# A change to a kernel

A Trainium2 kernel in raw Bass. Each change is traced through the code before it is run; then its result is given, and at the end why.

## The inputs

From the reference program:

~~~python
kernel_name = 'mk_conv_preact_d4_conv_nchw2048_r4_3a6150'
~~~

The reference program's inputs, by name, type and shape:

~~~text
x: float32 [4, 512, 16, 16]
L0_conv_w1: float32 [64, 512]
L0_conv_b1: float32 [64]
L0_conv_w2: float32 [64, 512]
L0_conv_b2: float32 [64]
L0_conv_w3: float32 [512, 512]
L0_conv_b3: float32 [512]
L0_conv_alpha: float32 [1]
L1_conv_conv_w: float32 [512, 512, 1, 9]
L1_conv_conv_b: float32 [512]
L1_conv_prelu_a: float32 []
L2_conv_w1: float32 [64, 512]
L2_conv_b1: float32 [64]
L2_conv_w2: float32 [64, 512]
L2_conv_b2: float32 [64]
L2_conv_w3: float32 [512, 512]
L2_conv_b3: float32 [512]
L2_conv_alpha: float32 [1]
L3_conv_W: float32 [512, 512, 9, 1]
L3_conv_b: float32 [512]
~~~

## The kernel

This version passes the check below. Parts that the changes do not touch are left out, as marked.

~~~python
from contextlib import ExitStack
import concourse.bass as bass
from concourse import mybir
from concourse.alu_op_type import AluOpType as ALU
F32 = mybir.dt.float32
BF16 = mybir.dt.bfloat16
ACT = mybir.ActivationFunctionType
AX_X = mybir.AxisListType.X
P = 128
N = 4
C = 512
K = C // P
T = 16
POS = T * T
PC = POS // P
D = C // 8
G = 32
CG = C // G
COLS = N * T
NC = N * K
EPS = 1e-5
B12_0, B3_0, AL_0, CB_1, PA_1, B12_2, B3_2, AL_2, CB_3, NPAR = 0, 1, 5, 6, 10, 11, 12, 16, 17, 21
SETS = 2
WARM_STATS = [9, 6, 12, 6]
# ... lines 25 to 36 stand in the diff
        self.mean = sem(f"mean_summed{l}")
        self.vadd = sem(f"set_variances_ready{l}")
        self.var = sem(f"var_summed{l}")
        self.gvar = sem(f"gvar_ready{l}")
        self.rstd = sem(f"rstd_ready{l}")
        self.neg = sem(f"mean_negated{l}")
        self.done = sem(f"norm_ready{l}")
class AttentionSems:
    def __init__(self, sem, l):
        self.xn_ready = sem(f"xn_ready{l}")
        self.xnT_mm = sem(f"xnT_mm{l}")
        self.xnT_copied = sem(f"xnT_copied{l}")
        self.e_mm = sem(f"e_mm{l}")
        self.e_ready = sem(f"e_ready{l}")
        self.a_mm = sem(f"a_mm{l}")
        self.r_ready = sem(f"r_ready{l}")
        self.s_mm = sem(f"s_mm{l}")
        self.nmx_ready = sem(f"nmx_ready{l}")
        self.exp_done = sem(f"exp_done{l}")
        self.p_ready = sem(f"p_ready{l}")
        self.pt_mm = sem(f"pt_mm{l}")
        self.pt_copied = sem(f"pt_copied{l}")
        self.o_mm = sem(f"o_mm{l}")
        self.rx_done = sem(f"rx_done{l}")
        self.x_done = sem(f"x_done{l}")
# ... lines 62 to 73 stand in the diff
        self.result = sem(f"last_strip_done{l}")
def preact_stack(nc, a):
    with ExitStack() as ctx:
        def sb(name, shape, dt=F32):
# ... lines 78 to 87 stand in the diff
        gavg = sb("gavg", [P, P])
        w12 = {l: sb(f"w12_{l}", [P, K, 2 * D]) for l in (0, 2)}
        w3 = {l: sb(f"w3_{l}", [P, K, C]) for l in (0, 2)}
        wc = {l: sb(f"wc_{l}", [P, K, C]) for l in (1, 3)}
        xw = sb("xw", [P, T, K, COLS])
        xh = sb("xh", [P, T, K, COLS])
        st = sb("st", [P, NC, SETS, 3])
        svar = sb("svar", [P, NC, SETS])
        dev = sb("dev", [P, NC, SETS])
        dev2 = sb("dev2", [P, NC, SETS])
        vadd = sb("vadd", [P, NC, SETS])
# ... lines 99 to 107 stand in the diff
        xnT = sb("xnT", [P, PC, C])
        e1 = sb("e1", [2 * D, POS])
        e2 = sb("e2", [2 * D, POS])
        prob = sb("prob", [P, PC, POS])
        probT = sb("probT", [P, PC, POS])
        mx = sb("mx", [P, PC])
        nmx = sb("nmx", [P, PC])
        rsum = sb("rsum", [P, PC])
        rrec = sb("rrec", [P, PC])
        rel = sb("rel", [P, K, POS])
# ... lines 118 to 129 stand in the diff
        s_small = sem("small_loaded")
        s_w12 = {l: sem(f"w12_loaded{l}") for l in (0, 2)}
# ... lines 132 to 137 stand in the diff
        att = {l: AttentionSems(sem, l) for l in (0, 2)}
        scan = {l: ScanSems(sem, l) for l in (1, 3)}
        s_dve = sem("vector_chain")
        image_rows = {0: xw, 2: xh}
# ... lines 142 to 148 stand in the diff
            first = K if l in (0, 2) else NC - K
            return [(0, first), (first, NC)]
        def images(engine, image):
            image(0, 0, first=True)
            with engine.Fori(0, (N - 2) // 2) as pair:
                image(pair * 2 + 1, 1)
                image(pair * 2 + 2, 0)
            image(N - 1, 1, last=True)
        def o_bank(m):
            return bank[(4, 4, 5, 6)[m]][:, (0, POS, 0, 0)[m]:(POS, 2 * POS, POS, POS)[m]]
        block = ctx.enter_context(nc.Block())
        @block.sync
        def _(sp):
            sp.dma_start(x0[:, 0, 0:K // 2], a["x"][:, 0, 0:K // 2]).then_inc(s_half[0], 16)
            sp.dma_start(gavg[:], a["gavg"]).then_inc(s_gavg, 16)
            sp.dma_start(par[:], a["par"]).then_inc(s_small, 16)
            sp.dma_start(ident[:], a["ident"]).then_inc(s_small, 16)
            sp.dma_start(w3[0][:], a["w3_0"]).then_inc(s_w3[0], 16)
            for n in range(1, N):
                sp.dma_start(x0[:, n], a["x"][:, n]).then_inc(s_x[n], 16)
            sp.dma_start(wc[1][:], a["wc1"]).then_inc(s_wc[1], 16)
            sp.dma_start(w12[2][:], a["w12_2"]).then_inc(s_w12[2], 16)
            sp.dma_start(w3[2][:], a["w3_2"]).then_inc(s_w3[2], 16)
            sp.dma_start(wc[3][:], a["wc3"]).then_inc(s_wc[3], 16)
            with sp.Fori(0, T - 1) as i:
                t = i * -1 + (T - 1)
# ... lines 175 to 181 stand in the diff
        @block.tensor
        def _(pe):
            def keep_warm(count):
                for _ in range(count):
                    nc.tensor.matmul(bank[7], zeros[:, 0:P], zeros[:], start=True, stop=True)
            def group_means(l, r):
                s = norm[l]
                c0, c1 = norm_rounds(l)[r]
                pe.wait_ge(s.stats, c1)
                if l == 0 and r == 0:
                    pe.wait_ge(s_gavg, 16)
                nc.tensor.matmul(bank[4][:, 0:(c1 - c0) * SETS], gavg[:], st[:, c0:c1, :, 1],
                                 start=True, stop=True).then_inc(s.mean, 1)
            def group_variances(l, r):
                s = norm[l]
                c0, c1 = norm_rounds(l)[r]
                pe.wait_ge(s.vadd, r + 1)
                nc.tensor.matmul(bank[5][:, 0:(c1 - c0) * SETS], gavg[:], vadd[:, c0:c1],
                                 start=True, stop=True).then_inc(s.var, 1)
            def attention(l):
                s = att[l]
                pe.wait_ge(s_w12[l], 16)
                def relu_branch(xn_s, m, done):
                    for k in range(K):
                        mm = nc.tensor.matmul(bank[2 + m // 2][:, m % 2 * POS:(m % 2 + 1) * POS],
                                              w3[l][:, k, m * P:(m + 1) * P], xn_s[:, k],
                                              start=(k == 0), stop=(k == K - 1))
                    if done:
                        mm.then_inc(s.a_mm, 1)
                if l == 0:
                    pe.wait_ge(s_small, 32)
                def image(n, h, first=False, last=False):
                    for k in range(K):
                        pe.wait_ge(s.xn_ready, n * K + k + 1)
                        mm = nc.tensor.matmul(bank[1][:, 0:POS], w12[l][:, k], xn[h][:, k],
                                              start=(k == 0), stop=(k == K - 1))
                    mm.then_inc(s.e_mm, 1)
                    if not first:
                        pe.wait_ge(s.x_done, n * K)
                    for pc in range(PC):
                        for k in range(K):
                            mm = nc.tensor.transpose(bank[6 + pc][:, k * P:(k + 1) * P],
                                                     xn[h][:, k, pc * P:(pc + 1) * P], ident[:])
                        mm.then_inc(s.xnT_mm, 1)
                    if first:
# ... lines 227 to 229 left out
                    for ic in range(PC):
                        rows = slice(ic * D, (ic + 1) * D)
                        mm = nc.tensor.matmul(scores[:, ic * POS:(ic + 1) * POS],
                                              e1[rows, ic * P:(ic + 1) * P], e2[rows], start=True, stop=True)
                    mm.then_inc(s.s_mm, 1)
                    if first:
                        group_means(l, 1)
                    if last:
                        group_means(l + 1, 0)
                    relu_branch(xn[h], 1, True)
                    if first:
                        group_variances(l, 1)
                    if last:
# ... lines 243 to 245 left out
                    for jc in range(PC):
                        for ic in range(PC):
                            mm = nc.tensor.transpose(bank[1 - jc][:, ic * P:(ic + 1) * P],
                                                     prob[:, ic, jc * P:(jc + 1) * P], ident[:])
                        mm.then_inc(s.pt_mm, 1)
                    relu_branch(xn[h], 3, True)
                    pe.wait_ge(s.xnT_copied, (n + 1) * PC)
                    pe.wait_ge(s.pt_copied, (n + 1) * PC)
                    for m in range(K):
                        for jc in range(PC):
                            mm = nc.tensor.matmul(o_bank(m),
                                                  xnT[:, jc, m * P:(m + 1) * P], probT[:, jc],
                                                  start=(jc == 0), stop=(jc == PC - 1))
                        if m:
                            mm.then_inc(s.o_mm, 1)
# ... lines 261 to 289 stand in the diff
                keep_warm(WARM_MEANS[l])
                group_variances(l, r)
                keep_warm(WARM_VARIANCES[l])
            pe.wait_ge(s_zeros, 1)
            for l in range(0, 4, 2):
# ... lines 295 to 301 stand in the diff
            act.dma_start(w12[0][:], a["w12_0"]).then_inc(s_w12[0], 16)
            def attention(l, b12, b3):
                s = att[l]
                def image(n, h, first=False, last=False):
                    act.wait_ge(s.e_mm, n + 1)
                    for rows in (slice(0, D), slice(D, 2 * D)):
                        nc.scalar.activation(e1[rows], bank[1][0:D, 0:POS], ACT.Relu,
                                             bias=par[0:D, b12:b12 + 1]).then_inc(s.e_ready, 1)
                        nc.scalar.activation(e2[rows], bank[1][D:2 * D, 0:POS], ACT.Relu,
                                             bias=par[D:2 * D, b12:b12 + 1]).then_inc(s.e_ready, 1)
                    act.wait_ge(s.xnT_mm, n * PC + 1)
                    nc.scalar.copy(xnT[:, 0], bank[6]).then_inc(s.xnT_copied, 1)
                    act.wait_ge(s.nmx_ready, n + 1)
                    for ic in range(PC):
                        nc.scalar.activation(prob[:, ic], scores[:, ic * POS:(ic + 1) * POS], ACT.Exp,
                                             bias=nmx[:, ic:ic + 1], accum_out=rsum[:, ic:ic + 1])\
                            .then_inc(s.exp_done, 1)
                    def normalise_next():
                        act.wait_ge(norm[l].done, 2)
                        for k in range(K):
                            src, dst = image_in(l, n + 1)[:, k], xn[1 - h][:, k]
                            if l == 2:
                                dst = dst.rearrange("p (t j) -> p t j", t=T)
                            c = (n + 1) * K + k
                            nc.scalar.activation(dst, src, ACT.Identity, bias=nmr[:, bass.ds(c, 1)],
                                                 scale=rstd[:, bass.ds(c, 1)]).then_inc(s.xn_ready, 1)
                    for m in range(K):
                        if m == 0:
# ... lines 330 to 336 stand in the diff
                        nc.scalar.activation(rel[:, m], bank[2 + m // 2][:, m % 2 * POS:(m % 2 + 1) * POS],
                                             ACT.Relu, bias=par[:, b3 + m:b3 + m + 1]).then_inc(s.r_ready, 1)
                    if first:
                        normalise_next()
                    if last:
                        scan_inputs(l + 1, image_rows[l], 0, range(N - 1))
                images(act, image)
            def scan_inputs(l, xr, r, ns):
                act.wait_ge(scan[l].bias, r + 1)
                for n in ns:
                    for k in range(K):
                        c = n * K + k
# ... lines 349 to 359 stand in the diff
        def _(dve):
            chain = [0]
            def link(ins):
                chain[0] += 1
                ins.then_inc(s_dve, 1)
                dve.wait_ge(s_dve, chain[0])
            def column_stats(l, n, k, src):
                nc.vector.bn_stats(st[:, n * K + k].rearrange("p a b -> p (a b)"), src).then_inc(norm[l].stats, 1)
            def image_stats(l, n):
                for k in range(K):
                    if l == 0:
                        if n == 0 and k % (K // 2) == 0:
                            dve.wait_ge(s_half[k // (K // 2)], 16)
                        column_stats(0, n, k, x0[:, n, k])
                    else:
                        column_stats(2, n, k, xw[:, :, k, n * T:(n + 1) * T])
            def set_variances(l, r):
                s = norm[l]
                c0, c1 = norm_rounds(l)[r]
                dve.wait_ge(s.stats, c1)
                nc.vector.tensor_scalar(svar[:, c0:c1], st[:, c0:c1, :, 2], SETS / POS, EPS, ALU.mult, ALU.add)\
                    .then_inc(s_dve, 1)
                chain[0] += 1
                dve.wait_ge(s.mean, r + 1)
                link(nc.vector.reduce_sum(gmean[:, c0:c1], bank[4][:, 0:(c1 - c0) * SETS]
                                          .rearrange("p (c s) -> p c s", s=SETS), AX_X))
                link(nc.vector.tensor_tensor(dev[:, c0:c1], st[:, c0:c1, :, 1],
                                             gmean[:, c0:c1].unsqueeze(2).to_broadcast([P, c1 - c0, SETS]),
# ... lines 388 to 394 stand in the diff
                dve.wait_ge(s.var, r + 1)
                nc.vector.reduce_sum(gvar[:, c0:c1], bank[5][:, 0:(c1 - c0) * SETS]
                                     .rearrange("p (c s) -> p c s", s=SETS), AX_X).then_inc(s.gvar, 1)
            def normalise_first(l):
                dve.wait_ge(norm[l].done, 1)
                for k in range(K):
                    dst = xn[0][:, k]
                    if l == 2:
                        dst = dst.rearrange("p (t j) -> p t j", t=T)
                    nc.vector.tensor_scalar(dst, image_in(l, 0)[:, k], rstd[:, k:k + 1], nmr[:, k:k + 1],
                                            ALU.mult, ALU.add).then_inc(att[l].xn_ready, 1)
            def attention(l, alpha):
                s = att[l]
                def image(n, h, first=False, last=False):
                    dve.wait_ge(s.xnT_mm, n * PC + 2)
                    nc.vector.tensor_copy(xnT[:, 1], bank[7]).then_inc(s.xnT_copied, 1)
                    dve.wait_ge(s.s_mm, n + 1)
                    nc.vector.reduce_max(mx[:], scores.rearrange("p (c j) -> p c j", c=PC), AX_X)\
                        .then_inc(s.chain, 1)
                    dve.wait_ge(s.chain, n * 2 + 1)
                    nc.vector.tensor_scalar(nmx[:], mx[:], -1.0, None, ALU.mult).then_inc(s.nmx_ready, 1)
                    if first:
                        set_variances(l, 1)
                    if last:
                        set_variances(l + 1, 0)
                    dve.wait_ge(s.exp_done, (n + 1) * PC)
                    nc.vector.reciprocal(rrec[:], rsum[:]).then_inc(s.chain, 1)
# ... lines 422 to 428 stand in the diff
                    if last:
                        variances(l + 1, 0)
                    def add_residual(m):
# ... lines 432 to 443 stand in the diff
                        first_states(l + 1, image_rows[l])
                    for i, ms in enumerate(((0, 1), (2,), (3,))):
                        dve.wait_ge(s.o_mm, n * 3 + i + 1)
                        for m in ms:
# ... lines 448 to 454 stand in the diff
                images(dve, image)
            def first_states(l, xr):
                def strip(v):
                    return v[:, :, 0:(N - 1) * T].rearrange("p k (n j) -> p k n j", j=T)
                def wide(v):
                    return v[:, 0:(N - 1) * K].rearrange("p (n k) -> p k n", k=K).unsqueeze(3)\
                        .to_broadcast([P, K, N - 1, T])
                dve.wait_ge(norm[l].done, 1)
# ... lines 463 to 517 stand in the diff
                    for h in range(2):
                        step(i * 2 + 1 + h, i * 2 + 2 + h, 1 - h)
                dve.wait_ge(s.taken, T - 1)
                step(T - 1, T - 2, 1)
                with dve.Fori(0, (T - 4) // 2) as i:
                    last = i * -2 + (T - 3)
                    for h in range(2):
                        step(i * 2 + T + h, last + -h, h)
                step(2 * T - 4, 1, 0)
                step(2 * T - 3, 0, 1)
            def first_image(l):
                def stats(n):
                    if l == 0 and n:
                        dve.wait_ge(s_x[n], 16)
                    image_stats(l, n)
                stats(0)
                set_variances(l, 0)
                variances(l, 0)
                if l == 2:
                    stats(1)
# ... lines 538 to 585 stand in the diff
                pool.wait_ge(s.taken, 1)
                nc.gpsimd.tensor_tensor(inb[:, 0], inb[:, 0], xr[:, 0], ALU.add).then_inc(s.last_in, 1)
                with pool.Fori(0, (T - 2) // 2) as i:
                    for h in range(2):
                        t = i * 2 + 1 + h
                        for u in units:
                            pool.wait_ge(s.state[u], t + 1)
                        nc.gpsimd.tensor_tensor(inb[:, t], state[:, 1 - h], bias, ALU.add).then_inc(s.taken, 1)
                def add_state(j, t, h):
                    for u in units:
                        pool.wait_ge(s.state[u], j + 1)
                    nc.gpsimd.tensor_tensor(xr[:, t], xr[:, t], state[:, h], ALU.add).then_inc(s.taken, 1)
                add_state(T - 1, T - 1, 1)
                with pool.Fori(0, (T - 2) // 2) as i:
                    last = i * -2 + (T - 2)
                    for h in range(2):
# ... lines 602 to 612 stand in the diff
    from concourse.bass_utils import run_bass_kernel_spmd
    def col(v):
        return np.asarray(v).reshape(K, P).T
    def weight(w):
        w = np.asarray(w)
        return np.ascontiguousarray(w.T.reshape(K, P, w.shape[0]).transpose(1, 0, 2))
    def whole(v):
        return np.repeat(np.asarray(v).reshape(1, 1), P, axis=0)
    i = {k: np.asarray(v) for k, v in inputs.items()}
    par = np.concatenate(
        [np.concatenate([i["L0_conv_b1"], i["L0_conv_b2"]])[:, None], col(i["L0_conv_b3"]), whole(i["L0_conv_alpha"]),
         col(i["L1_conv_conv_b"]), whole(i["L1_conv_prelu_a"]),
# ... lines 625 to 627 left out
    arrays = {
        "x": np.ascontiguousarray(i["x"].reshape(N, K, P, T, T).transpose(2, 0, 1, 4, 3)).reshape(P, N, K, POS),
        "par": np.ascontiguousarray(par),
# ... lines 631 to 642 left out
    aps["out"] = nc.dram_tensor("result", (P, T, K, COLS), F32, kind="ExternalOutput").ap()
    preact_stack(nc, aps)
    r = run_bass_kernel_spmd(nc, [{f"in_{k}": v for k, v in arrays.items()}], core_ids=[0])
    out = r.results[0]["result"].reshape(P, T, K, N, T)
    return np.ascontiguousarray(out.transpose(3, 2, 0, 1, 4)).reshape(N, C, T, T)
~~~

## The check

Each version is built for the chip and then run in the instruction-level simulator with its race detector on. The run must end, and the outputs must be finite and agree with the reference within bounds. A version can fail by a data race, a semaphore race, a deadlock, NaN or inf, wrong values, a read of memory that it has not written, or a refusal by the build. The simulator fills memory that was never written with NaN and refuses most reads of bytes that still belong to an earlier tile.

## Change 1, to the kernel above

~~~diff
--- before.py
+++ after.py
@@ -25,12 +25,8 @@
 WARM_MEANS = [3, 3, 3, 3]
 WARM_VARIANCES = [11, 11, 9, 11]
 TILE = 64
-WIDTH = {1: 2, 3: 1}
-ORDER = {
-    1: [(0, 0), (0, 1), (1, 0), (1, 1), (0, 2), (1, 2), (2, 0), (2, 1), (3, 0), (3, 1),
-        (0, 3), (1, 3), (2, 2), (3, 2), (2, 3), (3, 3)],
-    3: [(0, 0), (0, 1), (0, 2), (1, 0), (1, 1), (2, 0), (2, 1), (3, 0), (3, 1),
-        (1, 2), (2, 2), (3, 2), (0, 3), (1, 3), (2, 3), (3, 3)]}
+ORDER = [(0, 0), (0, 1), (0, 2), (1, 0), (1, 1), (2, 0), (2, 1), (3, 0), (3, 1),
+         (1, 2), (2, 2), (3, 2), (0, 3), (1, 3), (2, 3), (3, 3)]
 class NormSems:
     def __init__(self, sem, l):
         self.stats = sem(f"stats_ready{l}")
@@ -62,12 +58,16 @@
         self.chain = sem(f"softmax_chain{l}")
 class ScanSems:
     def __init__(self, sem, l):
-        units = range(K // WIDTH[l])
+        units = range(K)
         self.scaled = sem(f"first_state_scaled{l}")
         self.bias = sem(f"input_bias{l}")
         self.inb = sem(f"inputs_ready{l}")
         self.y = [sem(f"products_done{l}_{u}") for u in units]
-        self.terms = [sem(f"low_lin_ready{l}_{u}") for u in units]
+        self.sloped = [sem(f"sloped_branch_ready{l}_{u}") for u in units]
+        self.summed = [sem(f"first_products_summed{l}_{u}") for u in units]
+        self.cleared = sem(f"banks_cleared{l}")
+        self.seeded = sem(f"inputs_in_banks{l}")
+        self.share = sem(f"input_share_ready{l}")
         self.state = [sem(f"state_ready{l}_{u}") for u in units]
         self.taken = sem(f"state_taken{l}")
         self.last_in = sem(f"last_input{l}")
@@ -78,10 +78,9 @@
             return ctx.enter_context(nc.sbuf_tensor(name, shape, dt))
         def sem(name):
             return ctx.enter_context(nc.semaphore(name))
-        pair01 = ctx.enter_context(nc.psum_tensor("banks01", [P, 2, 512], F32))
-        bank = [pair01[:, b] for b in range(2)] \
-            + [ctx.enter_context(nc.psum_tensor(f"bank{b}", [P, 512], F32))[:] for b in range(2, 8)]
-        scores = pair01.rearrange("p b c -> p (b c)")[:, 512 - POS:512 + POS]
+        banks = ctx.enter_context(nc.psum_tensor("banks", [P, 8, 512], F32))
+        bank = [banks[:, b] for b in range(8)]
+        scores = banks.rearrange("p b c -> p (b c)")[:, 512 - POS:512 + POS]
         x0 = sb("x0", [P, N, K, POS])
         par = sb("par", [P, NPAR])
         ident = sb("ident", [P, P])
@@ -99,9 +98,11 @@
         gmean = sb("gmean", [P, NC])
         gvar = sb("gvar", [P, NC])
         mhalf = sb("mhalf", [P, NC])
-        rstd = sb("rstd", [P, NC])
+        affine = sb("affine", [P, 2, NC])
+        rstd, nmr = affine[:, 0], affine[:, 1]
+        root = sb("root", [P, NC])
+        signed = sb("signed", [P, 2, NC])
         gneg = sb("gneg", [P, NC])
-        nmr = sb("nmr", [P, NC])
         zeros = sb("zeros", [P, 512], BF16)
         warm = sb("warm", [P, 1])
         xn = [sb(f"xn{s}", [P, K, POS]) for s in range(2)]
@@ -118,12 +119,16 @@
         rx = sb("rx", [P, K, POS])
         state = sb("state", [P, 2, K, COLS])
         inb = sb("inb", [P, T, K, COLS])
-        low = sb("low", [P, K, COLS])
-        lin = sb("lin", [P, K, COLS])
+        sloped = sb("sloped", [P, K, COLS])
+        share = sb("share", [P, 2, K, COLS])
         rest = sb("rest", [P, K, COLS])
         negb = sb("negb", [P, K])
         bmr = sb("bmr", [P, NC])
         oma = sb("oma", [P, 1])
+        sign = sb("sign", [P, 1])
+        signal = sb("signal", [P, 1])
+        signb = sb("signb", [P, K])
+        bent = sb("bent", [P, K])
         s_half = [sem(f"first_image_loaded{h}") for h in range(2)]
         s_x = [None] + [sem(f"x_loaded{n}") for n in range(1, N)]
         s_gavg = sem("gavg_loaded")
@@ -132,6 +137,7 @@
         s_w3 = {l: sem(f"w3_loaded{l}") for l in (0, 2)}
         s_wc = {l: sem(f"wc_loaded{l}") for l in (1, 3)}
         s_mhalf = sem("mhalf_set")
+        s_sign = sem("sign_set")
         s_zeros = sem("zeros_set")
         s_out = sem("out_stored")
         norm = [NormSems(sem, l) for l in range(4)]
@@ -142,7 +148,11 @@
         def image_in(l, n):
             if l == 0:
                 return x0[:, n]
-            return xw.rearrange("p w k (n h) -> p n k h w", n=N)[:, n]
+            return xw.rearrange("p w k (n h) -> p n k w h", n=N)[:, n]
+        def by_rows(l, v):
+            return v if l == 0 else v.rearrange("p (h w) -> p w h", w=T)
+        def in_order(l, v):
+            return v if l == 0 else v.rearrange("p (w h) -> p w h", h=T)
         def image_out(l, n):
             return image_rows[l].rearrange("p t k (n j) -> p n k t j", n=N)[:, n]
         def norm_rounds(l):
@@ -175,7 +185,7 @@
                 sp.wait_ge(scan[3].taken, i + T)
                 sp.dma_start(a["out"][:, t], xh[:, t]).then_inc(s_out, 16)
             for p in range(2):
-                sp.wait_ge(scan[3].result, (p + 1) * K // 2 // WIDTH[3])
+                sp.wait_ge(scan[3].result, (p + 1) * K // 2)
                 ks = slice(p * K // 2, (p + 1) * K // 2)
                 sp.dma_start(a["out"][:, 0, ks], xh[:, 0, ks]).then_inc(s_out, 16)
             sp.wait_ge(s_out, 16 * (T - 1 + 2))
@@ -261,29 +271,41 @@
                         if m == 1:
                             pe.wait_ge(s.r_ready, (n + 1) * K)
                 images(pe, image)
-            def scan_layer(l):
-                s, width = scan[l], WIDTH[l]
-                units = K // width
-                pe.wait_ge(s_wc[l], 16)
-                def step(q, h):
-                    seen = set()
-                    for j, (k, m) in enumerate(ORDER[l]):
-                        u, v = k // width, m // width
-                        first = all(o[1] // width != v for o in ORDER[l][:j])
-                        final = all(o[1] // width != v for o in ORDER[l][j + 1:])
-                        if u not in seen:
-                            pe.wait_ge(s.state[u], q + 1)
-                            seen.add(u)
-                        for c in range(0, P, TILE):
-                            mm = nc.tensor.matmul(
-                                bank[units * h + v][c:c + TILE, (m - v * width) * COLS:(m - v * width + 1) * COLS],
-                                wc[l][:, k, m * P + c:m * P + c + TILE], state[:, h, k],
-                                start=first, stop=final, skip_group_check=True)
-                        if final:
-                            mm.then_inc(s.y[v], 1)
+            def scan_step(l, q, h, seeded):
+                s = scan[l]
+                seen = set()
+                for j, (k, m) in enumerate(ORDER):
+                    first = all(o[1] != m for o in ORDER[:j])
+                    final = all(o[1] != m for o in ORDER[j + 1:])
+                    if seeded and j == 0:
+                        pe.wait_ge(s.seeded, q)
+                    if k not in seen:
+                        pe.wait_ge(s.state[k], q + 1)
+                        seen.add(k)
+                    for c in range(0, P, TILE):
+                        mm = nc.tensor.matmul(
+                            bank[K * h + m][c:c + TILE, 0:COLS], wc[l][:, k, m * P + c:m * P + c + TILE],
+                            state[:, h, k], start=first and not seeded, stop=final, skip_group_check=True)
+                    if final:
+                        mm.then_inc(s.y[m], 1)
+            def clear_banks():
+                pe.wait_ge(norm[1].gvar, 2)
+                for b in range(K, 2 * K):
+                    mm = nc.tensor.matmul(bank[b][:, 0:COLS], zeros[:, 0:P], zeros[:, 0:COLS],
+                                          start=True, stop=True, skip_group_check=True)
+                mm.then_inc(scan[1].cleared, 1)
+            def prelu_scan():
+                pe.wait_ge(s_wc[1], 16)
+                scan_step(1, 0, 0, False)
+                scan_step(1, 1, 1, True)
+                with pe.Fori(0, T - 2) as i:
+                    for h in range(2):
+                        scan_step(1, i * 2 + 2 + h, h, True)
+            def relu_scan():
+                pe.wait_ge(s_wc[3], 16)
                 with pe.Fori(0, T - 1) as i:
                     for h in range(2):
-                        step(i * 2 + h, h)
+                        scan_step(3, i * 2 + h, h, False)
             def critical_norm(l, r):
                 keep_warm(WARM_STATS[l])
                 group_means(l, r)
@@ -295,7 +317,11 @@
                 critical_norm(l, 0)
                 attention(l)
                 critical_norm(l + 1, 1)
-                scan_layer(l + 1)
+                if l == 0:
+                    clear_banks()
+                    prelu_scan()
+                else:
+                    relu_scan()
         @block.scalar
         def _(act):
             act.dma_start(x0[:, 0, K // 2:], a["x"][:, 0, K // 2:]).then_inc(s_half[1], 16)
@@ -330,7 +356,7 @@
                             act.wait_ge(s.a_mm, n * 2 + 1)
                         if m == 2:
                             act.wait_ge(s.pt_mm, n * PC + 1)
-                            nc.scalar.copy(probT[:, 0], bank[1][:, 0:POS]).then_inc(s.pt_copied, 1)
+                            nc.scalar.copy(by_rows(l, probT[:, 0]), in_order(l, bank[1][:, 0:POS])).then_inc(s.pt_copied, 1)
                             if not last and not first:
                                 normalise_next()
                             act.wait_ge(s.a_mm, n * 2 + 2)
@@ -349,11 +375,41 @@
                         nc.scalar.activation(inb[:, 1:, k, n * T:(n + 1) * T], xr[:, 1:, k, n * T:(n + 1) * T],
                                              ACT.Identity, bias=bmr[:, c:c + 1], scale=rstd[:, c:c + 1])\
                             .then_inc(scan[l].inb, 1)
+            def step_inputs(q, t, h):
+                s = scan[1]
+                if isinstance(q, int) and q == 1:
+                    act.wait_ge(s.cleared, 1)
+                elif not (isinstance(q, int) and q == 0):
+                    for k in range(K):
+                        act.wait_ge(s.state[k], q)
+                if not (isinstance(q, int) and q == 0):
+                    nc.scalar.copy(banks[:, K * h:K * h + K, 0:COLS], inb[:, t]).then_inc(s.seeded, 1)
+                nc.scalar.activation(share[:, h], inb[:, t], ACT.Identity, scale=oma[:, 0:1]).then_inc(s.share, 1)
+            def prelu_inputs():
+                s = scan[1]
+                act.wait_ge(s_sign, 1)
+                act.wait_ge(s.inb, NC)
+                step_inputs(0, 1, 0)
+                step_inputs(1, 2, 1)
+                with act.Fori(0, (T - 4) // 2) as i:
+                    for h in range(2):
+                        step_inputs(i * 2 + 2 + h, i * 2 + 3 + h, h)
+                step_inputs(T - 2, T - 1, 0)
+                act.wait_ge(s.taken, T - 1)
+                step_inputs(T - 1, T - 2, 1)
+                with act.Fori(0, (T - 4) // 2) as i:
+                    last = i * -2 + (T - 3)
+                    for h in range(2):
+                        step_inputs(i * 2 + T + h, last + -h, h)
+                step_inputs(2 * T - 4, 1, 0)
+                act.wait_ge(s.last_in, 1)
+                step_inputs(2 * T - 3, 0, 1)
             act.wait_ge(s_zeros, 1)
             nc.scalar.activation(warm[:], zeros[:, 0:1], ACT.Exp)
             act.wait_ge(s_small, 32)
             attention(0, B12_0, B3_0)
             scan_inputs(1, xw, 1, (N - 1,))
+            prelu_inputs()
             attention(2, B12_2, B3_2)
             scan_inputs(3, xh, 1, (N - 1,))
         @block.vector
@@ -388,7 +444,11 @@
                                              ALU.subtract))
                 link(nc.vector.tensor_tensor(dev2[:, c0:c1], dev[:, c0:c1], dev[:, c0:c1], ALU.mult))
                 nc.vector.tensor_tensor(vadd[:, c0:c1], svar[:, c0:c1], dev2[:, c0:c1], ALU.add).then_inc(s.vadd, 1)
-                nc.vector.tensor_scalar(gneg[:, c0:c1], gmean[:, c0:c1], -1.0, None, ALU.mult).then_inc(s.neg, 1)
+                if l == 2:
+                    nc.vector.tensor_scalar(signed[:, 1, c0:c1], gmean[:, c0:c1], sign[:, 0:1], -1.0, ALU.mult, ALU.mult)\
+                        .then_inc(s.neg, 1)
+                else:
+                    nc.vector.tensor_scalar(gneg[:, c0:c1], gmean[:, c0:c1], -1.0, None, ALU.mult).then_inc(s.neg, 1)
             def variances(l, r):
                 s = norm[l]
                 c0, c1 = norm_rounds(l)[r]
@@ -422,7 +482,7 @@
                     dve.wait_ge(s.chain, n * 2 + 2)
                     for ic in range(PC):
                         nc.vector.tensor_scalar(prob[:, ic], prob[:, ic], rrec[:, ic:ic + 1],
-                                                par[:, alpha:alpha + 1], ALU.mult, ALU.mult)\
+                                                alpha, ALU.mult, ALU.mult)\
                             .then_inc(s.p_ready, 1)
                     if first:
                         variances(l, 1)
@@ -432,12 +492,16 @@
                         dve.wait_ge(s.r_ready, n * K + m + 1)
                         dst, r, x = rx[:, m], rel[:, m], image_in(l, n)[:, m]
                         if l == 2:
-                            dst, r = (v.rearrange("p (t j) -> p t j", t=T) for v in (dst, r))
-                        nc.vector.tensor_tensor(dst, r, x, ALU.add).then_inc(s.rx_done, 1)
+                            dst, r = by_rows(l, dst), r.rearrange("p (w h) -> p w h", h=T)
+                        if l == 2:
+                            nc.vector.scalar_tensor_tensor(dst, x, sign[:, 0:1], r, ALU.mult, ALU.add)\
+                                .then_inc(s.rx_done, 1)
+                        else:
+                            nc.vector.tensor_tensor(dst, r, x, ALU.add).then_inc(s.rx_done, 1)
                     add_residual(0)
                     add_residual(1)
                     dve.wait_ge(s.pt_mm, n * PC + 2)
-                    nc.vector.tensor_copy(probT[:, 1], bank[0][:, 0:POS]).then_inc(s.pt_copied, 1)
+                    nc.vector.tensor_copy(by_rows(l, probT[:, 1]), in_order(l, bank[0][:, 0:POS])).then_inc(s.pt_copied, 1)
                     add_residual(2)
                     add_residual(3)
                     if last:
@@ -448,7 +512,11 @@
                             dve.wait_ge(s.rx_done, n * K + m + 1)
                             o, r = (v.rearrange("p (t j) -> p t j", t=T)
                                     for v in (o_bank(m), rx[:, m]))
-                            nc.vector.tensor_tensor(image_out(l, n)[:, m], o, r, ALU.add).then_inc(s.x_done, 1)
+                            if l == 0:
+                                nc.vector.scalar_tensor_tensor(image_out(l, n)[:, m], r, sign[:, 0:1], o,
+                                                               ALU.mult, ALU.add).then_inc(s.x_done, 1)
+                            else:
+                                nc.vector.tensor_tensor(image_out(l, n)[:, m], o, r, ALU.add).then_inc(s.x_done, 1)
                         for m in ms:
                             dve.wait_ge(s.x_done, n * K + m + 1)
                             column_stats(l + 1, n, m, image_out(l, n)[:, m])
@@ -463,55 +531,69 @@
                 nc.vector.tensor_tensor(strip(rest), strip(xr[:, 0]), wide(rstd), ALU.mult).then_inc(scan[l].scaled, 1)
                 dve.wait_ge(scan[l].scaled, 1)
                 nc.vector.tensor_tensor(strip(state[:, 0]), strip(rest), wide(nmr), ALU.add)
-            def scan_layer(l, xr, cb):
+            def scan_layer(l, xr):
                 s = scan[l]
-                nc.vector.tensor_scalar(negb[:], par[:, cb:cb + K], -1.0, None, ALU.mult).then_inc(s_dve, 1)
-                chain[0] += 1
-                width = WIDTH[l]
-                units = K // width
-                def chunks(u):
-                    return slice(u * width, (u + 1) * width)
+                if l == 3:
+                    nc.vector.tensor_scalar(negb[:], par[:, CB_3:CB_3 + K], -1.0, None, ALU.mult).then_inc(s_dve, 1)
+                    chain[0] += 1
                 dve.wait_ge(norm[l].done, 2)
                 for k in range(K):
                     c = (N - 1) * K + k
                     mm = nc.vector.tensor_scalar(state[:, 0, k, (N - 1) * T:], xr[:, 0, k, (N - 1) * T:],
                                                  rstd[:, c:c + 1], nmr[:, c:c + 1], ALU.mult, ALU.add)
-                    if (k + 1) % width == 0:
-                        mm.then_inc(s.state[k // width], 1)
-                def product(u, h):
-                    return bank[units * h + u][:, 0:width * COLS].rearrange("p (m c) -> p m c", m=width)
+                    mm.then_inc(s.state[k], 1)
+                def product(k, h):
+                    return bank[K * h + k][:, 0:COLS]
                 def is_last(q):
                     return isinstance(q, int) and q == 2 * T - 3
                 def new_state(q, h):
                     return xr[:, 0] if is_last(q) else state[:, 1 - h]
-                def relu_state(q, t, h, u):
-                    dve.wait_ge(s.y[u], q + 1)
-                    nc.vector.scalar_tensor_tensor(new_state(q, h)[:, u], product(u, h)[:, 0], negb[:, u:u + 1],
-                                                   inb[:, t, u], ALU.max, ALU.add)\
-                        .then_inc(s.result if is_last(q) else s.state[u], 1)
-                def prelu_low(q, t, h, u):
-                    dve.wait_ge(s.y[u], q + 1)
-                    nc.vector.tensor_tensor(low[:, chunks(u)], product(u, h),
-                                            negb[:, chunks(u)].unsqueeze(2).to_broadcast([P, width, COLS]),
-                                            ALU.max).then_inc(s.terms[u], 1)
-                def prelu_lin(q, t, h, u):
-                    nc.vector.scalar_tensor_tensor(lin[:, chunks(u)], product(u, h), par[:, PA_1:PA_1 + 1],
-                                                   inb[:, t, chunks(u)], ALU.mult, ALU.add)\
-                        .then_inc(s.terms[u], 1)
-                def prelu_state(q, t, h, u):
-                    dve.wait_ge(s.terms[u], q * 2 + 2)
-                    nc.vector.scalar_tensor_tensor(new_state(q, h)[:, chunks(u)], low[:, chunks(u)], oma[:, 0:1],
-                                                   lin[:, chunks(u)], ALU.mult, ALU.add)\
-                        .then_inc(s.result if is_last(q) else s.state[u], 1)
-                stages = [(stage, u) for u in range(units)
-                          for stage in {1: (prelu_low, prelu_lin, prelu_state), 3: (relu_state,)}[l]]
+                def relu_state(q, t, h, k):
+                    dve.wait_ge(s.y[k], q + 1)
+                    nc.vector.scalar_tensor_tensor(new_state(q, h)[:, k], product(k, h), negb[:, k:k + 1],
+                                                   inb[:, t, k], ALU.max, ALU.add)\
+                        .then_inc(s.result if is_last(q) else s.state[k], 1)
+                def summed(q, k, h):
+                    return rest[:, k] if isinstance(q, int) and q == 0 else product(k, h)
+                def prelu_sum(q, t, h, k):
+                    dve.wait_ge(s.y[k], q + 1)
+                    nc.vector.tensor_tensor(rest[:, k], product(k, h), inb[:, t, k], ALU.add).then_inc(s.summed[k], 1)
+                def prelu_sloped(q, t, h, k):
+                    if isinstance(q, int) and q == 0:
+                        dve.wait_ge(s.summed[k], 1)
+                    else:
+                        dve.wait_ge(s.y[k], q + 1)
+                    nc.vector.scalar_tensor_tensor(sloped[:, k], summed(q, k, h), par[:, PA_1:PA_1 + 1],
+                                                   share[:, h, k], ALU.mult, ALU.add).then_inc(s.sloped[k], 1)
+                def prelu_state(q, t, h, k):
+                    dve.wait_ge(s.sloped[k], q + 1)
+                    nc.vector.scalar_tensor_tensor(new_state(q, h)[:, k], sloped[:, k], bent[:, k:k + 1],
+                                                   summed(q, k, h), ALU.add, ALU.max)\
+                        .then_inc(s.result if is_last(q) else s.state[k], 1)
+                def relu_step(q, t, h):
+                    for k in range(K):
+                        relu_state(q, t, h, k)
+                def prelu_step(q, t, h):
+                    dve.wait_ge(s.share, q + 1)
+                    if isinstance(q, int) and q == 0:
+                        for k in range(K):
+                            prelu_sum(q, t, h, k)
+                    prelu_sloped(q, t, h, 0)
+                    prelu_sloped(q, t, h, 1)
+                    prelu_state(q, t, h, 0)
+                    prelu_state(q, t, h, 1)
+                    for k in range(2, K):
+                        prelu_sloped(q, t, h, k)
+                        prelu_state(q, t, h, k)
                 def step(q, t, h):
                     if not (isinstance(q, int) and q == 0):
                         dve.wait_ge(s.taken, q)
                     if is_last(q):
                         dve.wait_ge(s.last_in, 1)
-                    for stage, u in stages:
-                        stage(q, t, h, u)
+                    if l == 1:
+                        prelu_step(q, t, h)
+                    else:
+                        relu_step(q, t, h)
                 dve.wait_ge(s.inb, NC)
                 step(0, 1, 0)
                 with dve.Fori(0, (T - 2) // 2) as i:
@@ -538,48 +620,70 @@
                 normalise_first(l)
                 for n in range(1 if l == 0 else 2, N):
                     stats(n)
+            def prelu_constants():
+                slope = par[:, PA_1:PA_1 + 1]
+                nc.vector.tensor_scalar(oma[:], slope, -1.0, 1.0, ALU.mult, ALU.add).then_inc(s_dve, 1)
+                nc.vector.tensor_scalar(sign[:], slope, 1.0, 2.0, ALU.is_le, ALU.mult).then_inc(s_dve, 1)
+                chain[0] += 1
+                chain[0] += 1
+                dve.wait_ge(s_dve, chain[0])
+                link(nc.vector.tensor_scalar(sign[:], sign[:], -1.0, None, ALU.add))
+                nc.vector.tensor_scalar(signal[:], par[:, AL_0:AL_0 + 1], sign[:, 0:1], None, ALU.mult)\
+                    .then_inc(s_dve, 1)
+                chain[0] += 1
+                nc.vector.tensor_copy(signed[:, 0], sign[:, 0:1].to_broadcast([P, NC])).then_inc(s_dve, 1)
+                chain[0] += 1
+                link(nc.vector.tensor_scalar(signb[:], par[:, CB_1:CB_1 + K], sign[:, 0:1], None, ALU.mult))
+                nc.vector.tensor_scalar(bent[:], signb[:], oma[:, 0:1], -1.0, ALU.mult, ALU.mult).then_inc(s_sign, 1)
+                dve.wait_ge(s_sign, 1)
             nc.vector.memset(zeros[:], 0.0).then_inc(s_zeros, 1)
             nc.vector.memset(mhalf[:], -0.5).then_inc(s_mhalf, 1)
             first_image(0)
             dve.wait_ge(s_small, 32)
-            nc.vector.tensor_scalar(oma[:], par[:, PA_1:PA_1 + 1], -1.0, 1.0, ALU.mult, ALU.add)\
-                .then_inc(s_mhalf, 1)
-            attention(0, AL_0)
+            prelu_constants()
+            attention(0, signal[:, 0:1])
             set_variances(1, 1)
             variances(1, 1)
-            scan_layer(1, xw, CB_1)
+            scan_layer(1, xw)
             dve.wait_ge(scan[1].taken, 2 * T - 2)
-            dve.wait_ge(scan[1].result, K // WIDTH[1])
+            dve.wait_ge(scan[1].result, K)
             first_image(2)
-            attention(2, AL_2)
+            attention(2, par[:, AL_2:AL_2 + 1])
             set_variances(3, 1)
             variances(3, 1)
-            scan_layer(3, xh, CB_3)
+            scan_layer(3, xh)
         @block.gpsimd
         def _(pool):
+            def layer_bias(l):
+                return signb[:] if l == 1 else par[:, CB_3:CB_3 + K]
             def input_bias(l, r, c0, c1):
-                cb = CB_1 if l == 1 else CB_3
                 pool.wait_ge(norm[l].done, r + 1)
                 nc.gpsimd.tensor_tensor(bmr[:, c0:c1].rearrange("p (n k) -> p n k", k=K),
                                         nmr[:, c0:c1].rearrange("p (n k) -> p n k", k=K),
-                                        par[:, cb:cb + K].unsqueeze(1).to_broadcast([P, (c1 - c0) // K, K]), ALU.add)\
+                                        layer_bias(l).unsqueeze(1).to_broadcast([P, (c1 - c0) // K, K]), ALU.add)\
                     .then_inc(scan[l].bias, 1)
             def inverse_std(l):
                 s = norm[l]
                 for r, (c0, c1) in enumerate(norm_rounds(l)):
                     pool.wait_ge(s.gvar, r + 1)
-                    nc.gpsimd.tensor_tensor(rstd[:, c0:c1], gvar[:, c0:c1], mhalf[:, c0:c1], ALU.pow)\
+                    plain = root if l == 2 else rstd
+                    nc.gpsimd.tensor_tensor(plain[:, c0:c1], gvar[:, c0:c1], mhalf[:, c0:c1], ALU.pow)\
                         .then_inc(s.rstd, 1)
                     pool.wait_ge(s.neg, r + 1)
                     pool.wait_ge(s.rstd, r + 1)
-                    nc.gpsimd.tensor_tensor(nmr[:, c0:c1], gneg[:, c0:c1], rstd[:, c0:c1], ALU.mult)\
-                        .then_inc(s.done, 1)
+                    if l == 2:
+                        nc.gpsimd.tensor_tensor(affine[:, :, c0:c1], signed[:, :, c0:c1],
+                                                root[:, c0:c1].unsqueeze(1).to_broadcast([P, 2, c1 - c0]), ALU.mult)\
+                            .then_inc(s.done, 1)
+                    else:
+                        nc.gpsimd.tensor_tensor(nmr[:, c0:c1], gneg[:, c0:c1], rstd[:, c0:c1], ALU.mult)\
+                            .then_inc(s.done, 1)
                     if l in scan:
                         input_bias(l, r, c0, c1)
-            def scan_layer(l, xr, cb):
+            def scan_layer(l, xr):
                 s = scan[l]
-                units = range(K // WIDTH[l])
-                bias = par[:, cb:cb + K].unsqueeze(2).to_broadcast([P, K, COLS])
+                units = range(K)
+                bias = layer_bias(l).unsqueeze(2).to_broadcast([P, K, COLS])
                 for u in units:
                     pool.wait_ge(s.state[u], 1)
                 nc.gpsimd.tensor_tensor(inb[:, 0], state[:, 0], bias, ALU.add).then_inc(s.taken, 1)
@@ -602,11 +706,12 @@
                         add_state(i * 2 + T + h, last + -h, h)
             pool.wait_ge(s_mhalf, 1)
             inverse_std(0)
+            pool.wait_ge(s_sign, 1)
             inverse_std(1)
-            scan_layer(1, xw, CB_1)
+            scan_layer(1, xw)
             inverse_std(2)
             inverse_std(3)
-            scan_layer(3, xh, CB_3)
+            scan_layer(3, xh)
 def kernel(**inputs):
     import numpy as np
     import concourse.bacc as bacc
~~~

### Trace

1. Hunks in order.
 - Constants: `WIDTH` goes and one `ORDER` serves both scans.
 - `ScanSems`: K units; `terms` becomes `sloped`, `summed`, `cleared`, `seeded` and `share`.
 - PSUM: one `banks` tensor [P, 8, 512].
 - SBUF: `affine` (holding rstd and nmr), `root`, `signed`, `sloped`, `share`, `sign`, `signal`, `signb`, `bent`; semaphore `s_sign`.
 - `image_in`, `by_rows`, `in_order`: layer 2 positions in (w h) order.
 - SP: `result` count.
 - PE: `scan_step`, `clear_banks`, `prelu_scan`, `relu_scan`; main loop.
 - ACT: reordered probT copy, `step_inputs`, `prelu_inputs`.
 - DVE: sign in the norm and residual, new PReLU stages, `prelu_constants`.
 - Pool: sign in `inverse_std`, `layer_bias`, extra wait.

2. Arithmetic. With X = p + inb and inb = x + b, `prelu_sloped` gives aX + (1-a)inb = ap + inb. Adding `bent` = -(1-a)b gives a(p+b) + x. The max with X = (p+b) + x is PReLU for a <= 1. For a > 1 everything carries sign -1, and the max of the negated terms is the negated min, which is right. Layer 0 emits sign·image through `signal` and `sign` times r. Layer 2 undoes it with rstd = sign·root, nmr = -sign·mean·root and `scalar_tensor_tensor(dst, x, sign[:, 0:1], r...)`. Consistent.

3. Position order in layer 2. xn is now (w h); prob rows and columns are both (w h). `by_rows(l, probT[:, 0])` stores the i axis as (h w), and rx is also stored (h w) from rel (w h) and x [w, h]. o therefore comes out (h w), as `image_out` needs. Closed.

4. `prelu_constants`. oma and sign are both waited through `chain[0]` before the in-place -1, which is linked. signal, signed and signb follow, and the link after signb covers them. bent increments `s_sign`, which DVE, ACT and Pool wait for. `signed[:, 1]` is guarded by `s.neg`, and root by `s.rstd`. The old increment of `s_mhalf` for oma is gone; Pool's printed wait is for 1, met by the memset. Closed.

5. Seeding and the written bits. Do start=False matmuls add onto ACT's seed? The Trainium skill's PSUM page says ACT writes leave the bits alone and matmul writes set them. Banks 0-3: `scan_step(1, 0, 0, False)` has start=True on the first matmul of each m, for both 64-partition halves, setting columns 0:64. Banks 4-7: `clear_banks` does the same with zeros over 128 partitions, and ACT waits `s.cleared`. No later start touches those banks inside the scan. Accumulation works.

6. Step counts. PE: q=0, 1, then `Fori(0, T - 2)` gives 2..29. ACT: 0, 1, 2..13, 14, 15, 16..27, 28, 29 with t = 1, 2, 3..14, 15, 14, 13..2, 1, 0, equal to the DVE list. `seeded` reaches q at step q, matching `pe.wait_ge(s.seeded, q)`. `share` reaches q+1. ACT at q=2 waits state[k] >= 2, which DVE step 0 supplies; at q=29 it waits 29, which step 27 supplies. No cycle appears.

7. Reuse within the scan. ACT reseeds the banks of step q after every state[k] >= q, so DVE step q-2 has read both the banks and `share[:, h]`. Pool overwrites inb[:, t] after state >= t+1, which follows DVE step t-1, which waited `share` >= t and so follows ACT's reads. ACT at q=15 waits `taken` >= 15, so inb[14] is written; at q=29 it waits `last_in`. `state[:, 1-h]` is written after y of step q, so PE's reads in step q-1 are over. Each DVE operation has only one PSUM tensor input. Closed.

8. Entry to the scan. Banks 4 and 5 are read by DVE in the layer 1 norm; `pe.wait_ge(norm[1].gvar, 2)` comes after both reads. Bank 7's earlier writers are PE itself. The last xnT copies out of banks 6 and 7 were waited through `xnT_copied`. Closed.

9. Exit from the scan. The old layer 1 used `bank[units * h + v]` with units = 2, so banks 0-3 only. Now `bank[K * h + m]` at h=1, m=3 is bank 7. Who else writes bank 7? `nc.tensor.matmul(bank[7], zeros[:, 0:P], zeros[:], start=True, stop=True)` in `keep_warm`. After `prelu_scan()` with l == 0, the PE loop goes to l = 2 and calls `critical_norm(2, 0)`, whose first line is `keep_warm(WARM_STATS[l])`: 12 matmuls over all 512 columns of bank 7.
 Is there a wait between the last matmul of q=29 and these? The end of `scan_step` is `mm.then_inc(s.y[m], 1)`; the loop ends, the `for` line is followed directly by `critical_norm(l, 0)`, and `keep_warm` contains no wait. The first wait is in `group_means`, on `s.stats`, after the writes.

10. DVE at q=29 (h=1) for k=3 waits `dve.wait_ge(s.y[k], q + 1)`, that is y[3] >= 30, set by PE's last scan matmul. It then runs `prelu_sloped` reading `product(3, 1)` = bank 7 columns 0:64, and `prelu_state` reading the same again after the `sloped` wait. PE already overwrites these columns with zeros at that time. DVE's increment of `s.result` is waited only by DVE (`dve.wait_ge(scan[1].result, K)`), and reaches PE only through layer 2's stats, behind the keep-warm matmuls. So a PE write and DVE reads of the same bytes, in one bank and the same quadrants, are unordered. The skill's PSUM page also names such simultaneous access a bank collision.

11. Other places. In layer 3 the h=1 banks also include 7, but no keep-warm follows. Bank 4 and 5 writes of layer 2's norm wait on stats, which DVE issues after `result`. SP's `result` waits of 2 and 4 match K increments. The four-bank ACT write is within the PSUM tensor, fp32 throughout.

12. Forecast: no earlier fault was found at build or in layers 0 and 1 before the scan's last step. The unordered keep-warm writes on bank 7 against DVE's reads at q=29 exist on every schedule, so the race detector should report them; spoiled values would be a consequence. A data race is expected.

Verdict before the run: it fails with a data race (chance of passing: 4 in 100).

### Result

The version failed with a data race.

~~~text
PsumBankConflict: PSUM bank conflict (core 0): DVE READ(banks) and the earlier PE WRITE(banks) both use PSUM bank 7, partitions 0-31, and nothing orders them: the earlier instruction is PE instruction #1195 and engine DVE is only synchronized with PE instructions through #1183.
Prior Instruction I-549 :  PE Matmult out=[dt.float32@banks_set+3584:[[4096, 128], [1, 512]]] in=[dt.bfloat16@zeros_set:[[512, 128], [1, 512]], dt.bfloat16@zeros_set:[[512, 128], [1, 128]]] start_tensor_calc=True stop_tensor_calc=True tile_size=(128, 128) tile_position=(0, 0) 
Current Instruction I-1696 : DVE TensorScalarPtr wait:S[products_done1_3]>=30 out=[dt.float32@sloped_set+192:[[256, 128], [1, 64]]] in=[dt.float32@banks_set+3584:[[4096, 128], [1, 64]], dt.float32@par_set+10:[[21, 128], [1, 1]], dt.float32@share_set+448:[[512, 128], [1, 64]]] op0=AluOpType.mult reverse0=False op1=AluOpType.add reverse1=False apply_transpose=False is_tensor_scalar_addr=False is_scalar_tensor_tensor=True is_tensor_tensor_scan=False negate_second_output=False  update:S[sloped_branch_ready1_3]++1
~~~

## Trying a fix

Steps 9 and 10 found this: I-549 is a `keep_warm(WARM_STATS[l])` matmul on bank 7, I-1696 is `prelu_sloped` for k=3 behind `products_done1_3` >= 30. PE needs a wait on DVE's K last `result` increments; placed after the loop, it covers all last-step banks.

~~~diff
--- before.py
+++ after.py
@@ -302,4 +302,5 @@
                     for h in range(2):
                         scan_step(1, i * 2 + 2 + h, h, True)
+                pe.wait_ge(scan[1].result, K)
             def relu_scan():
                 pe.wait_ge(s_wc[3], 16)
~~~

DVE raises `result` once per k in the last `prelu_state`, each behind its `sloped` wait, so K counts mean that every read of banks 4 to 7 has ended. Those increments need only PE's finished `y` signals, plus Pool's and ACT's inputs, so no cycle forms. DVE's own wait on the same count is unaffected. The remaining risk is a fault in layers 2 and 3, which the first run never finished; the orders and layouts traced there agree. Chance of passing: 88 in 100.

The patched version passed the check.

The run confirms, in the simulator only and not on a chip, that the race is gone and that layers 2 and 3 finish with right values. The patch cures the fault: PE's writes now follow DVE's last reads. It gives up the overlap of the `WARM_STATS` matmuls before layer 2's norm with the end of DVE's last step. The same wait could stand directly after `prelu_scan()` in the main loop.

## Why change 1 failed

The rule is in both the message and the Trainium skill's PSUM page: two engines on one bank and quadrant must be ordered. Before the change, layer 1 used `bank[units * h + v]` with two units, banks 0 to 3, so the same warm-ups hit nothing live. A chip could be harmed, depending on timing: a collision error and wrong reads, or zeros in place of the sums.

The trace in hindsight. Steps 9 and 10 decided it; step 9 holds, and step 10 holds but for one phrase, named below. Recounted: 12 warm-up matmuls for l=2, 30 products for q=0 to 29, SP waits 2 and 4. Step 10's overwrite "at that time" is possible timing; the missing order is what is certain. The patched version has the same scan, and its run shows, in the simulator only, right values for the slope that was drawn; the other sign of step 2 rests on its arithmetic alone.

To carry over. When a scan spreads over more PSUM banks, list every access of another engine to the same quadrants of the newly used banks before and after it, dummy and warm-up matmuls included, and find the wait that orders each one against the scan's own accesses.
